# A change to a kernel

A Trainium2 kernel in raw Bass. Each change is traced through the code before it is run; then its result is given, and at the end why.

## The inputs

From the reference program:

~~~python
kernel_name = 'mk_metaformer_d1_conv_nchw128_8407f7'
_drawn_inputs = setup_inputs
def setup_inputs(seed: int = 0):
    np.random.seed(seed)
    _w = jnp.asarray
    def _rec_inputs():
        import jax
        import jax.numpy as jnp
        _gk = jax.random.key(seed)
        x = -8.268e-05 + 0.9999 * jax.random.normal(jax.random.fold_in(_gk, 1), (32, 128, 112, 112), jnp.float32)
        return x
    x = _rec_inputs()
    def _L0_conv_setup():
        import jax, jax.numpy as jnp
        import numpy as np
        from jax import lax
        STRIDE = (1, 1)
        PAD = ((1, 1), (1, 1))
        def ste_sign(x, alpha):
            q = jnp.sign(x)
            e = jnp.tanh(alpha * x)
            return lax.stop_gradient(q - e) + e
        def dwconv(x, w, channels):
            return lax.conv_general_dilated(x, w, window_strides=STRIDE, padding=PAD, dimension_numbers=('NCHW', 'OIHW', 'NCHW'), feature_group_count=channels)
        key = jax.random.key(seed)
        k1, k2 = jax.random.split(key)
        x = jax.random.normal(k1, (32, 128, 112, 112), dtype=jnp.float32)
        weight = jax.random.normal(k2, (128, 1, 3, 3), dtype=jnp.float32)
        alpha_x = jnp.ones((), dtype=jnp.float32)
        alpha_w = jnp.ones((), dtype=jnp.float32)
        return {'x': x, 'weight': weight, 'alpha_x': alpha_x, 'alpha_w': alpha_w}
    _L0_conv_all = _L0_conv_setup()
    _L0_conv_in = {k: v for k, v in _L0_conv_all.items() if k in ('weight', 'alpha_x', 'alpha_w', )}
    del _L0_conv_all
    def _L0_ffn_setup():
        import jax, jax.numpy as jnp
        import numpy as np
        BN_EPS = 1e-05
        key = jax.random.key(seed)
        k1, k2, k3 = jax.random.split(key, 3)
        B, T, I, H = (64, 2048, 128, 128)
        x = jax.random.normal(k1, (B, T, I), dtype=jnp.float32)
        W = jax.random.normal(k2, (H, I), dtype=jnp.float32) * (1.0 / np.sqrt(I))
        V = jnp.linalg.qr(jax.random.normal(k3, (H, H), dtype=jnp.float32))[0]
        gamma = jnp.ones((H,), dtype=jnp.float32)
        beta = jnp.zeros((H,), dtype=jnp.float32)
        return {'x': x, 'W': W, 'V': V, 'gamma': gamma, 'beta': beta}
    _L0_ffn_all = _L0_ffn_setup()
    _L0_ffn_in = {k: v for k, v in _L0_ffn_all.items() if k in ('W', 'V', 'gamma', 'beta', )}
    del _L0_ffn_all
    return {
        "x": x,
        "L0_conv_weight": _L0_conv_in["weight"],
        "L0_conv_alpha_x": _L0_conv_in["alpha_x"],
        "L0_conv_alpha_w": _L0_conv_in["alpha_w"],
        "L0_ffn_W": _L0_ffn_in["W"],
        "L0_ffn_V": _L0_ffn_in["V"],
        "L0_ffn_gamma": _L0_ffn_in["gamma"],
        "L0_ffn_beta": _L0_ffn_in["beta"],
    }
def setup_inputs(seed=0):
    import zlib
    import numpy as np
    out = dict(_drawn_inputs(seed))
    spreads = {'L0_ffn_gamma': (1.0, 0.6), 'L0_ffn_beta': (0.0, 2.0)}
    factors = {'L0_ffn_V': 2.853}
    for name, (base, spread) in spreads.items():
        noise = np.random.default_rng([zlib.crc32(name.encode()), seed]).standard_normal(out[name].shape)
        drawn = base * np.exp(spread * noise) if base else spread * noise
        out[name] = jnp.asarray(drawn.astype(out[name].dtype))
    for name, factor in factors.items():
        out[name] = (out[name] * factor).astype(out[name].dtype)
    return out
~~~

## The kernel

This version passes the check below. Parts that the changes do not touch are left out, as marked.

~~~python
from contextlib import ExitStack
import concourse.bass as bass
from concourse import mybir
F32 = mybir.dt.float32
F32R = mybir.dt.float32r
BF16 = mybir.dt.bfloat16
I32 = mybir.dt.int32
ACT = mybir.ActivationFunctionType
ALU = mybir.AluOpType
AX = mybir.AxisListType
NB, CH, HT, WD = 32, 128, 112, 112
TAPS = 3
CL, WR = 8, 16
# ... lines 14 to 27 stand in the diff
        return
    eng.wait_ge(sem, count)
def conv_phase(nc, x, weight, x2, stat2):
    with ExitStack() as ctx:
        def sb(name, shape, dt=F32):
            return ctx.enter_context(nc.sbuf_tensor(name, shape, dt))
        def ps(name, shape, dt=F32):
            return ctx.enter_context(nc.psum_tensor(name, shape, dt))
        def sem(name):
            return ctx.enter_context(nc.semaphore(name))
        X = sb("X", [128, XBUFS, CC, TN])
# ... lines 39 to 72 stand in the diff
        var1_eps = sem("var1_eps")
        xn_ready, hi_ready, sg_ready, lo_ready = sem("xn_ready"), sem("hi_ready"), sem("sg_ready"), sem("lo_ready")
        conv_done, d_ready, d_added = sem("conv_done"), sem("d_ready"), sem("d_added")
        sq2_ready, sq2_added, x2_ready = sem("sq2_ready"), sem("sq2_added"), sem("x2_ready")
        stat2_summed, stat2_ready, stat2_stored = sem("stat2_summed"), sem("stat2_ready"), sem("stat2_stored")
        block = ctx.enter_context(nc.Block())
        LOAD = 16 * CL * BG
        x_rows = x.rearrange("b (cl cc) h w -> b cl h cc w", cc=CC)
# ... lines 81 to 86 stand in the diff
                top, bottom = isinstance(q, int) and q == 0, isinstance(q, int) and q == BANDS - 1
                lo, hi = (1 if top else 0), (WR - 1 if bottom else WR)
                for cl in range(CL):
                    for b in range(BG):
                        dst = X[cl * WR + lo:cl * WR + hi, buf].rearrange("p c (b w) -> p c b w", b=BG)[:, :, b]
                        src = x_rows[bass.ds(g * BG + b, 1), cl]
                        sp.dma_start(dst, src[0, bass.ds(BR * q - 1 + lo, hi - lo)]).then_inc(x_loaded, 16)
            def store_tile(q, g, buf):
                for cl in range(CL):
                    for b in range(BG):
                        src = X[cl * WR + 1:cl * WR + 1 + BR, buf].rearrange("p c (b w) -> p c b w", b=BG)[:, :, b]
                        sp.dma_start(x2_rows[cl, bass.ds(q, 1), bass.ds(g * BG + b, 1)][0, 0], src).then_inc(x2_stored, 16)
            def store_stats(q, g):
                for s in range(2):
                    src = stat_out[1:1 + BR, s].rearrange("p (b w) -> p b w", b=BG)
                    sp.dma_start(stat2_rows[s, bass.ds(q, 1)][0, :, bass.ds(g * BG, BG)], src).then_inc(stat2_stored, 16)
            sp.wait_ge(x_cleared, 3)
            for cl in range(CL):
# ... lines 105 to 149 stand in the diff
            for dy in range(TAPS):
                pool.wait_ge(masks_ready, step)
                nc.gpsimd.affine_select(out=diag[:, dy], in_=diag[:, dy], compare_op=ALU.not_equal, fill=1.0,
                                        base=1 - dy, pattern=[[-1, 128]], channel_multiplier=1).then_inc(masks_ready, 1)
                step += 1
                for base, cm, pat in ((0, 1, [[-WR, CL], [0, WR]]), (WR - 1, -1, [[WR, CL], [0, WR]])):
                    pool.wait_ge(masks_ready, step)
                    nc.gpsimd.affine_select(out=diag[:, dy].rearrange("p (c r) -> p c r", r=WR),
                                            in_=diag[:, dy].rearrange("p (c r) -> p c r", r=WR),
                                            compare_op=ALU.is_ge, fill=0.0, base=base, pattern=pat,
                                            channel_multiplier=cm).then_inc(masks_ready, 1)
                    step += 1
                for ro in (0, WR - 1):
                    pool.wait_ge(masks_ready, step)
                    nc.gpsimd.memset(diag[:, dy].rearrange("p (c r) -> p c r", r=WR)[:, :, ro], 0.0).then_inc(masks_ready, 1)
                    step += 1
            nc.gpsimd.memset(same_row[:, :], 0.0).then_inc(masks_ready, 1)
            nc.gpsimd.memset(row_mask[:, :], 1.0).then_inc(masks_ready, 1)
            nc.gpsimd.memset(eps1[:, :], LN1_EPS).then_inc(masks_ready, 1)
            step += 3
            for k in range(1 - CL, CL):
                pool.wait_ge(masks_ready, step)
                nc.gpsimd.affine_select(out=same_row[:, :], in_=same_row[:, :], compare_op=ALU.not_equal, fill=1.0 / CH,
                                        base=k * WR, pattern=[[-1, 128]], channel_multiplier=1).then_inc(masks_ready, 1)
                step += 1
            for cl in range(CL):
                for q, r in ((0, 0), (BANDS - 1, WR - 1)):
                    pool.wait_ge(masks_ready, step)
                    nc.gpsimd.affine_select(out=row_mask[:, q:q + 1], in_=row_mask[:, q:q + 1], compare_op=ALU.not_equal,
                                            fill=0.0, base=-(cl * WR + r), pattern=[[0, 1]],
                                            channel_multiplier=1).then_inc(masks_ready, 1)
                    step += 1
            pool.wait_ge(masks_ready, step)
# ... lines 183 to 230 stand in the diff
            nc.scalar.activation(band_sg[:, :, :, :].rearrange("p c d m -> p (c d m)"),
# ... lines 232 to 308 stand in the diff
            for cc in range(CC):
                for dx in range(TAPS):
                    for dy in range(TAPS):
                        w1 = wcol[:, cc, dy * TAPS + dx:dy * TAPS + dx + 1]
                        if dy == 0:
                            i = nc.vector.tensor_scalar(full[:, cc, dx], diag[:, dy], w1, None, ALU.mult)
                        else:
                            dve.wait_ge(rstd_step, n)
                            i = nc.vector.scalar_tensor_tensor(full[:, cc, dx], diag[:, dy], w1, full[:, cc, dx],
                                                               ALU.mult, ALU.add)
                        i.then_inc(rstd_step, 1)
                        n += 1
            base = n
            dve.wait_ge(rstd_step, base)
            nc.vector.tensor_copy(band_hi[:, :, :, :].rearrange("p c d m -> p (c d m)"),
                                  full.rearrange("p c d m -> p (c d m)")).then_inc(full_ready, 1)
            dve.wait_ge(full_ready, 1)
            nc.vector.tensor_tensor(band_lo[:, :, :, :].rearrange("p c d m -> p (c d m)"),
                                    full.rearrange("p c d m -> p (c d m)"),
# ... lines 328 to 366 stand in the diff
                else:
# ... lines 368 to 468 stand in the diff
            tile(0, False, True, True)
            with pe.Fori(1, TILES - 2) as t:
                tile(pe.snap(t), True, True, True)
            tile(TILES - 2, True, True, False)
            tile(TILES - 1, True, False, False)
            sum_stats2(TILES - 1)
STEPS = 8
BLOCKS = WD // STEPS
QUAD = 4
IMG_GROUPS = 2
IMGS = NB // IMG_GROUPS
COLS = IMGS * BANDS
PARTS = 3
HALF = BLOCKS // 2
WINDOW_BUFS = 3
TOLERANCE = 2.0 ** -22
def rstd_phase(nc, stat2, rparts):
    with ExitStack() as ctx:
        def sb(name, shape, dt=F32):
            return ctx.enter_context(nc.sbuf_tensor(name, shape, dt))
        def sem(name):
            return ctx.enter_context(nc.semaphore(name))
        moments = sb("moments", [COLS, 2, IMG_GROUPS, BR, WD])
        rstd = sb("rstd", [COLS, IMG_GROUPS, BR, WD])
        work = sb("work", [COLS, IMG_GROUPS, BR, WD])
        ident = sb("ident_r", [128, 128])
        left = sb("left", [WD, BR * IMG_GROUPS, COLS])
        part = [sb(f"part{i}", [WD, BR * IMG_GROUPS, COLS], BF16) for i in range(PARTS)]
        per_bank = 512 // COLS
        banks = BR * IMG_GROUPS // per_bank
        turned = ctx.enter_context(nc.psum_tensor("turned", [WD, banks, per_bank, COLS], F32))
        loaded, ident_ready, squared, var_ready, seeded = (sem(n) for n in ("loaded", "ident_ready", "squared", "var_ready", "seeded"))
        step, rstd_ready, turned_ready, left_ready, parts_stored = (sem(n) for n in ("step", "rstd_done", "turned_ready", "left_ready", "parts_stored"))
        part_ready = sem("part_ready")
        block = ctx.enter_context(nc.Block())
        flat = lambda t: t.rearrange("p g r w -> p (g r w)")
        @block.sync
        def _(sp):
            src = stat2.rearrange("s r (g b) q w -> s g (b q) r w", g=IMG_GROUPS)
            for s in range(2):
                for g in range(IMG_GROUPS):
                    sp.dma_start(moments[:, s, g], src[s, g]).then_inc(loaded, 16)
            dst = rparts.rearrange("r g p j s c -> p (j s) (r g) c")
            for i in range(PARTS):
                sp.wait_ge(part_ready, 1 + i)
                sp.dma_start(dst[i], part[i][:, :, :]).then_inc(parts_stored, 16)
            sp.wait_ge(parts_stored, 16 * PARTS)
        @block.gpsimd
        def _(pool):
            nc.gpsimd.memset(ident[:, :], 0.0).then_inc(ident_ready, 1)
            pool.wait_ge(ident_ready, 1)
            nc.gpsimd.affine_select(out=ident[:, :], in_=ident[:, :], compare_op=ALU.not_equal, fill=1.0, base=0,
                                    pattern=[[-1, 128]], channel_multiplier=1).then_inc(ident_ready, 1)
        @block.scalar
        def _(act):
# ... lines 524 to 571 left out
    for part in range(PARTS):
# ... lines 573 to 576 left out
def statistics_phase(nc, x2, rparts, W, V, gamma, beta, wT, vT, bias_q):
    with ExitStack() as ctx:
        def sb(name, shape, dt=F32):
            return ctx.enter_context(nc.sbuf_tensor(name, shape, dt))
        def sem(name):
            return ctx.enter_context(nc.semaphore(name))
        quads = WD // QUAD
        total = BR * IMG_GROUPS * quads
        X = sb("X_stat", [128, IMG_GROUPS, COLS, WD])
        R = sb("R_stat", [128, IMG_GROUPS, BLOCKS, COLS], BF16)
# ... lines 587 to 646 left out
        def _(dve):
# ... lines 648 to 656 left out
            def body(row, g, j, first):
                for i in range(2):
# ... lines 659 to 663 left out
                    src = X[:, g, :, bass.ds(j * STEPS + i * QUAD, QUAD)].rearrange("p c s -> p s c")
# ... lines 665 to 717 left out
def scan_phase(nc, x2, rparts, wT, vT, bias_q, out):
    with ExitStack() as ctx:
        def sb(name, shape, dt=F32):
            return ctx.enter_context(nc.sbuf_tensor(name, shape, dt))
        def sem(name):
            return ctx.enter_context(nc.semaphore(name))
        X = sb("X_scan", [128, WINDOW_BUFS, COLS, WD])
        R = sb("R_scan", [128, WINDOW_BUFS, BLOCKS, COLS], BF16)
        T = sb("T_scan", [128, IMG_GROUPS, 2, QUAD, COLS])
        Y = sb("Y", [128, IMG_GROUPS, STEPS, COLS])
# ... lines 728 to 735 left out
        both = range(IMG_GROUPS)
# ... lines 737 to 757 left out
        def run_bodies(eng, u, parity, groups, then, body, before_last=None):
            def place(u, parity, g, b):
                window = (u + 1 - g) // 2
                return (IMG_GROUPS * window + g) % WINDOW_BUFS, (parity + 1 - g) % 2 * HALF + b
# ... lines 762 to 796 left out
        def one_by_one_sync(sp):
            src = x2.rearrange("c r b q w -> r q c b w")
            dst = out.rearrange("b c (q r) w -> q r c b w", r=BR)
            def row(n, q, r):
                before, through = sp.snap(n * 16 + 16), sp.snap((n + 1) * BLOCKS + 1)
# ... lines 802 to 821 left out
        def one_by_one_vector(dve):
            nc.vector.memset(y_seq[:, STEPS - 1], 0.0).then_inc(q_y, 1)
            nc.vector.memset(small[:, 3:4], 0.0).then_inc(q_added, 1)
            def body(m, n, q, j):
                part = x_row[:, :, bass.ds(j * STEPS, STEPS)]
# ... lines 827 to 850 left out
        def _(sp):
            sp.wait_ge(pick_ready, 1)
            for g in both:
                src, half = x2_win[BR - 1, g], WD // 2
# ... lines 855 to 860 left out
            def window_through(w, g, refill):
                held = (lambda v: v) if isinstance(w, int) else sp.snap
                buf = held((IMG_GROUPS * w + g) % WINDOW_BUFS)
# ... lines 864 to 866 left out
                if not isinstance(w, int) or w > 0:
                    for b in range(IMGS):
                        src = X[:, bass.ds(buf, 1), b * BANDS:(b + 1) * BANDS][:, 0]
# ... lines 870 to 923 left out
        def _(dve):
            def scale(g, m_next, place, i):
                buf, j = place
                wait(dve, spread_done[g], 2 * m_next + i + 1)
                src = X[:, buf, :, bass.ds(j * STEPS + i * QUAD, QUAD)].rearrange("p c s -> p s c")
                nc.vector.tensor_tensor(T[:, g, i], src, RB[:, g, i], ALU.mult).then_inc(scaled[g], 1)
            def add_states(g, m, place, i):
                buf, j = place
                wait(dve, y_ready[g], m * STEPS + (i + 1) * QUAD)
                part = X[:, buf, :, bass.ds(j * STEPS + i * QUAD, QUAD)]
# ... lines 934 to 941 left out
            def unit(u, parity, groups, then):
                run_bodies(dve, u, parity, groups, then, body, lambda: wait_window(dve, u, parity, then))
                if isinstance(u, int) and u < IMG_GROUPS:
                    last = Y[:, u, STEPS - 1]
# ... lines 946 to 974 left out
        def _(pe):
            def spread(g, place, i, half):
                buf, j = place
# ... lines 978 to 1016 left out
def build(nc, x, conv_weight, W, V, gamma, beta, out):
    x2 = nc.dram_tensor("x2", (CH, BR, NB, BANDS, WD), F32, kind="Internal").ap()
    stat2 = nc.dram_tensor("stat2", (2, BR, NB, BANDS, WD), F32, kind="Internal").ap()
# ... lines 1020 to 1024 left out
        bias = ctx.enter_context(nc.sbuf_tensor("bias", [128, 1], F32))
# ... lines 1026 to 1046 left out
~~~

## The check

Each version is built for the chip and then run in the instruction-level simulator with its race detector on. The run must end, and the outputs must be finite and agree with the reference within bounds. A version can fail by a data race, a semaphore race, a deadlock, NaN or inf, wrong values, a read of memory that it has not written, or a refusal by the build. The simulator fills memory that was never written with NaN and refuses most reads of bytes that still belong to an earlier tile.

## Change 1, to the kernel above

~~~diff
--- before.py
+++ after.py
@@ -14,14 +14,17 @@
 CC = CH // CL
 BR = WR - 2
 BANDS = HT // BR
-BG = 4
+BG = 2
 GROUPS = NB // BG
 TILES = BANDS * GROUPS
 TN = BG * WD
-PAIRS = CC // 2
+SC = 4
+SLOTS = CC // SC
+BC = 2
+BANKS = SC // BC
 PITCH = WD + 2
-LEAD = 1
-XBUFS = 3
+LEAD = 2
+XBUFS = 6
 LN1_EPS, LN2_EPS, BN_EPS = 1e-6, 1e-5, 1e-5
 def wait(eng, sem, count):
     if isinstance(count, int) and count <= 0:
@@ -39,34 +42,36 @@
         band_hi = sb("band_hi", [128, CC, TAPS, 128], F32R)
         band_lo = sb("band_lo", [128, CC, TAPS, 128], F32R)
         band_sg = sb("band_sg", [128, CC, TAPS, 128], F32R)
-        xn = sb("xn", [128, 2, 2, TN])
-        xn_hi = sb("xn_hi", [128, 2, 2, BG, PITCH], F32R)
-        xn_lo = sb("xn_lo", [128, 2, 2, BG, PITCH], F32R)
-        xn_sg = sb("xn_sg", [128, 2, 2, BG, PITCH], F32R)
-        acc_sq1 = sb("acc_sq1", [128, 2, TN])
-        acc_sq2 = sb("acc_sq2", [128, 2, TN])
-        acc_d = sb("acc_d", [128, 2, TN])
+        xn = sb("xn", [128, 2, SC, TN])
+        xn_hi = sb("xn_hi", [128, 2, SC, BG, PITCH], F32R)
+        xn_lo = sb("xn_lo", [128, 2, SC, BG, PITCH], F32R)
+        xn_sg = sb("xn_sg", [128, 2, SC, BG, PITCH], F32R)
+        acc_sq1 = sb("acc_sq1", [128, SC, TN])
+        acc_sq2 = sb("acc_sq2", [128, SC, TN])
+        acc_d = sb("acc_d", [128, SC, TN])
         mean1 = sb("mean1", [128, XBUFS, TN])
-        rstd1 = sb("rstd1", [128, TN])
+        rstd1 = sb("rstd1", [128, 2, TN])
+        guess = sb("guess", [128, TN])
         newton = sb("newton", [128, TN])
         stat_out = sb("stat_out", [WR, 2, TN])
         same_row = sb("same_row", [128, 128])
         masks = sb("masks", [128, BANDS + 1])
         row_mask = masks[:, 0:BANDS]
         eps1 = masks[:, BANDS:BANDS + 1]
-        conv = ps("conv", [128, 2, 512])
-        sq = ps("sq", [128, 2, 512])
-        sq2b = ps("sq2b", [128, 2, 512])
-        stats = ps("stats", [128, 2, 512])
-        full = X[:, 2].rearrange("p c n -> p (c n)")[:, 0:CC * TAPS * 128].rearrange(
-            "p (c d m) -> p c d m", c=CC, d=TAPS)
-        diag = X[:, 1].rearrange("p c n -> p (c n)")[:, 0:TAPS * 128].rearrange("p (d m) -> p d m", m=128)
-        wcol = X[:, 1].rearrange("p c n -> p (c n)")[:, TAPS * 128:TAPS * 128 + CC * TAPS * TAPS].rearrange(
-            "p (c k) -> p c k", c=CC)
+        conv = ps("conv", [128, BANKS, 512])
+        sq = ps("sq", [128, BANKS, 512])
+        sq2b = ps("sq2b", [128, BANKS, 512])
+        stats = ps("stats", [128, 2, 2, 256])
+        mean_sum, var_sum, stats2_sum = stats[:, 0, 0, 0:TN], stats[:, 1, 0, 0:TN], stats[:, :, 1, 0:TN]
+        spare = X[:, 2:XBUFS].rearrange("p x c n -> p (x c n)")
+        diag = spare[:, 0:TAPS * 128].rearrange("p (d m) -> p d m", m=128)
+        wcol = spare[:, TAPS * 128:TAPS * 128 + CC * TAPS * TAPS].rearrange("p (c k) -> p c k", c=CC)
+        full_at = CC * TN
+        full = spare[:, full_at:full_at + CC * TAPS * 128].rearrange("p (c d m) -> p c d m", c=CC, d=TAPS)
         x_loaded, x2_stored = sem("x_loaded"), sem("x2_stored")
         w_loaded, masks_ready, full_ready = sem("w_loaded"), sem("masks_ready"), sem("full_ready")
         band_ready, pads_zero = sem("band_ready"), sem("pads_zero")
-        x_cleared = sem("x_cleared")
+        x_cleared, tile_in = sem("x_cleared"), sem("tile_in")
         mean1_summed, mean1_ready = sem("mean1_summed"), sem("mean1_ready")
         centered, sq1_ready, sq1_added = sem("centered"), sem("sq1_ready"), sem("sq1_added")
         var1_summed, seed_ready, rstd_step, rstd_ready = sem("var1_summed"), sem("seed_ready"), sem("rstd_step"), sem("rstd_ready")
@@ -81,6 +86,19 @@
         x2_rows = x2.rearrange("(cl cc) r b q w -> cl q b r cc w", cc=CC)
         stat2_rows = stat2.rearrange("s r b q w -> s q r b w")
         flat = lambda t: t.rearrange("p a b -> p (a b)")
+        def lead_of(t, k, has_next, has_next2):
+            s = k + LEAD
+            if s < SLOTS:
+                return (t + 1, s) if has_next else None
+            return (t + 2, s - SLOTS) if has_next2 else None
+        def before(t, k, by, has_prev):
+            if k >= by:
+                return t, k - by
+            return (t - 1, SLOTS + k - by) if has_prev else None
+        def following(t, k, has_next):
+            if k + 1 < SLOTS:
+                return t, k + 1
+            return (t + 1, 0) if has_next else None
         @block.sync
         def _(sp):
             def load_tile(q, g, buf):
@@ -105,45 +123,52 @@
                 src = weight[cl * CC:(cl + 1) * CC].rearrange("c o i j -> o (c i j)")
                 sp.dma_start(wcol[cl * WR:(cl + 1) * WR].rearrange("p c k -> p (c k)"),
                              src.broadcast_to([WR, CC * TAPS * TAPS])).then_inc(w_loaded, 16)
-            load_tile(0, 0, 0)
-            sp.wait_ge(band_ready, 2)
-            sp.wait_ge(mean1_summed, 1)
-            load_tile(0, 1, 1)
-            sp.wait_ge(mean1_summed, 2)
-            load_tile(0, 2, 2)
+            for n in range(XBUFS - 1):
+                if n == 2:
+                    sp.wait_ge(band_ready, 2)
+                load_tile(0, n, n)
+                if n < XBUFS - 2:
+                    sp.wait_ge(x_loaded, (n + 1) * LOAD)
+                    sp.sem_inc(tile_in, 1)
             def wait_then_address(sem, count):
                 wait(sp, sem, count)
                 sp.wait_ge(band_ready, 2)
             def step(t, q, g, load_q, load_g):
                 def held(value):
                     return value if isinstance(value, int) else sp.snap(value)
-                buf = held(t % XBUFS)
-                x2_count, stat2_count = held((t + 1) * PAIRS), held(t + 1)
-                summed_count, stored_count = held(t + XBUFS), held((t + 1) * LOAD)
+                buf, load_buf = held(t % XBUFS), held((t + XBUFS - 1) % XBUFS)
+                x2_count, stat2_count = held((t + 1) * SLOTS), held(t + 1)
+                loaded_count, stored_count = held((t + XBUFS - 1) * LOAD), held(t * LOAD)
+                if not isinstance(t, int) or t + XBUFS - 1 <= TILES:
+                    wait(sp, x_loaded, loaded_count)
+                    sp.sem_inc(tile_in, 1)
+                wait_then_address(x2_stored, stored_count)
                 if load_q is not None:
-                    wait_then_address(mean1_summed, summed_count)
+                    load_tile(load_q, load_g, load_buf)
                 wait_then_address(x2_ready, x2_count)
                 store_tile(q, g, buf)
                 wait_then_address(stat2_ready, stat2_count)
                 store_stats(q, g)
-                if load_q is not None:
-                    wait_then_address(x2_stored, stored_count)
-                    load_tile(load_q, load_g, buf)
-            ahead = GROUPS - XBUFS
-            for t in range(ahead):
-                step(t, 0, t, 0, t + XBUFS)
-            with sp.Fori(ahead, TILES - GROUPS - XBUFS) as t:
+            def place(n):
+                return (n // GROUPS, n % GROUPS) if n < TILES else (None, None)
+            ahead = XBUFS - 1
+            peeled = GROUPS - ahead
+            for t in range(peeled):
+                step(t, 0, t, *place(t + ahead))
+            with sp.Fori(peeled, TILES - GROUPS - ahead) as t:
                 t = sp.snap(t)
-                step(t, t // GROUPS, t % GROUPS, (t + XBUFS) // GROUPS, (t + XBUFS) % GROUPS)
-            for t in range(TILES - GROUPS - XBUFS, TILES):
-                n = t + XBUFS
-                step(t, t // GROUPS, t % GROUPS, *((n // GROUPS, n % GROUPS) if n < TILES else (None, None)))
+                step(t, t // GROUPS, t % GROUPS, (t + ahead) // GROUPS, (t + ahead) % GROUPS)
+            with sp.Fori(TILES - GROUPS - ahead, TILES - ahead) as t:
+                t = sp.snap(t)
+                step(t, t // GROUPS, t % GROUPS, BANDS - 1, t - (TILES - GROUPS - ahead))
+            for t in range(TILES - ahead, TILES):
+                step(t, *place(t), None, None)
             sp.wait_ge(x2_stored, TILES * LOAD)
             sp.wait_ge(stat2_stored, TILES * 32)
         @block.gpsimd
         def _(pool):
-            nc.gpsimd.memset(X[:, 1], 0.0).then_inc(masks_ready, 1)
-            nc.gpsimd.memset(X[:, 2, CC - 3:CC], 0.0).then_inc(x_cleared, 1)
+            nc.gpsimd.memset(X[:, 2:4], 0.0).then_inc(masks_ready, 1)
+            nc.gpsimd.memset(X[:, 4:XBUFS], 0.0).then_inc(x_cleared, 1)
             pool.wait_ge(masks_ready, 1)
             nc.gpsimd.memset(newton[:, 0:1], 0.0).then_inc(x_cleared, 1)
             step = 1
@@ -183,48 +208,46 @@
             for ring in (xn_hi, xn_lo, xn_sg):
                 for side in (0, PITCH - 1):
                     nc.gpsimd.memset(ring[:, :, :, :, side].bitcast(F32), 0.0).then_inc(pads_zero, 1)
+            def mean_of(t):
+                return mean1[:, t % XBUFS].unsqueeze(1).broadcast_to([128, SC, TN])
             def center(t, k):
                 if k == 0:
                     wait(pool, mean1_ready, t + 1)
-                part = X[:, t % XBUFS, 2 * k:2 * k + 2]
-                nc.gpsimd.tensor_tensor(part, part, mean1[:, t % XBUFS].unsqueeze(1).broadcast_to([128, 2, TN]),
-                                        ALU.subtract).then_inc(centered, 1)
+                part = X[:, t % XBUFS, SC * k:SC * (k + 1)]
+                nc.gpsimd.tensor_tensor(part, part, mean_of(t), ALU.subtract).then_inc(centered, 1)
             def low_part(t, k):
-                n = t * PAIRS + k
+                n = t * SLOTS + k
                 wait(pool, hi_ready, n + 1)
-                wait(pool, conv_done, 2 * (n - 1))
-                nc.gpsimd.tensor_tensor(xn_lo[:, k % 2, :, :, 1:1 + WD], xn[:, k % 2].rearrange("p c (b w) -> p c b w", b=BG),
-                                        xn_hi[:, k % 2, :, :, 1:1 + WD].bitcast(F32), ALU.subtract).then_inc(lo_ready, 1)
+                wait(pool, conv_done, BANKS * (n - 1))
+                for c in range(SC):
+                    i = nc.gpsimd.tensor_tensor(xn_lo[:, k % 2, c, :, 1:1 + WD], xn[:, k % 2, c].rearrange("p (b w) -> p b w", b=BG),
+                                                xn_hi[:, k % 2, c, :, 1:1 + WD].bitcast(F32), ALU.subtract)
+                i.then_inc(lo_ready, 1)
             def add_mean(t, k):
-                n = t * PAIRS + k
+                n = t * SLOTS + k
                 wait(pool, d_added, n + 1)
                 wait(pool, sq2_ready, n + 1)
-                part = X[:, t % XBUFS, 2 * k:2 * k + 2]
-                nc.gpsimd.tensor_tensor(part, part, mean1[:, t % XBUFS].unsqueeze(1).broadcast_to([128, 2, TN]),
-                                        ALU.add).then_inc(x2_ready, 1)
+                part = X[:, t % XBUFS, SC * k:SC * (k + 1)]
+                nc.gpsimd.tensor_tensor(part, part, mean_of(t), ALU.add).then_inc(x2_ready, 1)
             def tile(t, has_prev, has_next, has_next2):
-                for k in range(PAIRS):
-                    s = k + LEAD
-                    if s < PAIRS:
-                        if has_next:
-                            center(t + 1, s)
-                    elif has_next2:
-                        center(t + 2, s - PAIRS)
-                    low_part(t, k)
-                    if k > 0:
-                        add_mean(t, k - 1)
-                    elif has_prev:
-                        add_mean(t - 1, PAIRS - 1)
-            for k in range(PAIRS):
+                for k in range(SLOTS):
+                    for work, at in ((low_part, following(t, k, has_next)),
+                                     (center, lead_of(t, k, has_next, has_next2)),
+                                     (add_mean, before(t, k, 2, has_prev))):
+                        if at is not None:
+                            work(*at)
+            for k in range(SLOTS):
                 center(0, k)
             for k in range(LEAD):
                 center(1, k)
+            low_part(0, 0)
             tile(0, False, True, True)
             with pool.Fori(1, TILES - 2) as t:
                 tile(pool.snap(t), True, True, True)
             tile(TILES - 2, True, True, False)
             tile(TILES - 1, True, False, False)
-            add_mean(TILES - 1, PAIRS - 1)
+            add_mean(TILES - 1, SLOTS - 2)
+            add_mean(TILES - 1, SLOTS - 1)
         @block.scalar
         def _(act):
             act.wait_ge(full_ready, 1)
@@ -232,77 +255,77 @@
                                  full.rearrange("p c d m -> p (c d m)"), ACT.Sign).then_inc(band_ready, 1)
             def copy_mean(t):
                 wait(act, mean1_summed, t + 1)
-                wait(act, x2_ready, (t - XBUFS + 1) * PAIRS)
-                nc.scalar.activation(mean1[:, t % XBUFS], stats[:, 0, 0:TN], ACT.Copy).then_inc(mean1_ready, 1)
+                wait(act, x2_ready, (t - 3) * SLOTS + 1)
+                nc.scalar.activation(mean1[:, t % XBUFS], mean_sum, ACT.Copy).then_inc(mean1_ready, 1)
             def square1(t, k):
-                n = t * PAIRS + k
+                n = t * SLOTS + k
                 wait(act, centered, n + 1)
                 wait(act, sq1_added, n)
-                nc.scalar.activation(sq[:, :, 0:TN], X[:, t % XBUFS, 2 * k:2 * k + 2], ACT.Square).then_inc(sq1_ready, 1)
+                nc.scalar.activation(sq[:, :, 0:BC * TN], X[:, t % XBUFS, SC * k:SC * (k + 1)].rearrange(
+                    "p (b c) n -> p b (c n)", b=BANKS), ACT.Square).then_inc(sq1_ready, 1)
             def seed(t):
                 wait(act, var1_summed, t + 1)
-                nc.scalar.activation(stats[:, 1, 0:TN], stats[:, 1, 0:TN], ACT.Identity, bias=eps1[:, 0:1]).then_inc(var1_eps, 1)
+                nc.scalar.activation(var_sum, var_sum, ACT.Identity, bias=eps1[:, 0:1]).then_inc(var1_eps, 1)
                 wait(act, var1_eps, t + 1)
-                wait(act, xn_ready, t * PAIRS)
-                nc.scalar.activation(rstd1[:, :], stats[:, 1, 0:TN], ACT.Abs_reciprocal_sqrt).then_inc(seed_ready, 1)
+                nc.scalar.activation(guess[:, :], var_sum, ACT.Abs_reciprocal_sqrt).then_inc(seed_ready, 1)
                 wait(act, seed_ready, 2 * t + 1)
-                nc.scalar.activation(newton[:, :], rstd1[:, :], ACT.Square).then_inc(seed_ready, 1)
-            def split(t, k):
-                n = t * PAIRS + k
+                nc.scalar.activation(newton[:, :], guess[:, :], ACT.Square).then_inc(seed_ready, 1)
+            def high_part(t, k):
+                n = t * SLOTS + k
                 wait(act, xn_ready, n + 1)
-                wait(act, conv_done, 2 * (n - 1))
-                src = xn[:, k % 2].rearrange("p c (b w) -> p c b w", b=BG)
-                for c in range(2):
-                    i = nc.scalar.activation(xn_hi[:, k % 2, c, :, 1:1 + WD], src[:, c], ACT.Copy)
+                wait(act, conv_done, BANKS * (n - 1))
+                for c in range(SC):
+                    i = nc.scalar.activation(xn_hi[:, k % 2, c, :, 1:1 + WD], xn[:, k % 2, c].rearrange("p (b w) -> p b w", b=BG), ACT.Copy)
                 i.then_inc(hi_ready, 1)
-                for c in range(2):
-                    i = nc.scalar.activation(xn_sg[:, k % 2, c, :, 1:1 + WD], src[:, c], ACT.Sign)
+            def signs(t, k):
+                for c in range(SC):
+                    i = nc.scalar.activation(xn_sg[:, k % 2, c, :, 1:1 + WD], xn[:, k % 2, c].rearrange("p (b w) -> p b w", b=BG), ACT.Sign)
                 i.then_inc(sg_ready, 1)
             def square2(t, k):
-                n = t * PAIRS + k
-                wait(act, d_ready, 2 * n + 2)
+                n = t * SLOTS + k
+                wait(act, d_ready, BANKS * (n + 1))
                 wait(act, sq2_added, n)
-                nc.scalar.activation(sq2b[:, :, 0:TN], X[:, t % XBUFS, 2 * k:2 * k + 2], ACT.Square).then_inc(sq2_ready, 1)
+                nc.scalar.activation(sq2b[:, :, 0:BC * TN], X[:, t % XBUFS, SC * k:SC * (k + 1)].rearrange(
+                    "p (b c) n -> p b (c n)", b=BANKS), ACT.Square).then_inc(sq2_ready, 1)
             def copy_stats(t):
                 wait(act, stat2_summed, t + 1)
+                wait(act, var1_summed, min(t + 3, TILES) if isinstance(t, int) else t + 3)
                 wait(act, stat2_stored, 32 * t)
-                nc.scalar.activation(stat_out[:, :, :], stats[0:WR, :, 0:TN], ACT.Copy).then_inc(stat2_ready, 1)
+                nc.scalar.activation(stat_out[:, :, :], stats2_sum[0:WR], ACT.Copy).then_inc(stat2_ready, 1)
             def tile(t, has_prev, has_next, has_next2):
-                for k in range(PAIRS):
-                    s = k + LEAD
-                    split(t, k)
-                    if s < PAIRS:
-                        if has_next:
-                            square1(t + 1, s)
-                    elif has_next2:
-                        square1(t + 2, s - PAIRS)
-                    if k > 0:
-                        square2(t, k - 1)
-                    elif has_prev:
-                        square2(t - 1, PAIRS - 1)
+                for k in range(SLOTS):
+                    if k == 1 and has_next2:
+                        copy_mean(t + 2)
+                    if following(t, k, has_next) is not None:
+                        high_part(*following(t, k, has_next))
+                        signs(*following(t, k, has_next))
                     if k == 2 and has_prev:
                         copy_stats(t - 1)
-                    if k == 6 and has_next2:
-                        copy_mean(t + 2)
-                    if k == 7 and has_next:
+                    if k == 2 and has_next:
                         seed(t + 1)
+                    for work, at in ((square1, lead_of(t, k, has_next, has_next2)),
+                                     (square2, before(t, k, 1, has_prev))):
+                        if at is not None:
+                            work(*at)
             copy_mean(0)
-            for k in range(PAIRS):
+            for k in range(SLOTS):
                 square1(0, k)
             copy_mean(1)
             seed(0)
             for k in range(LEAD):
                 square1(1, k)
+            high_part(0, 0)
+            signs(0, 0)
             tile(0, False, True, True)
             with act.Fori(1, TILES - 2) as t:
                 tile(act.snap(t), True, True, True)
             tile(TILES - 2, True, True, False)
             tile(TILES - 1, True, False, False)
-            square2(TILES - 1, PAIRS - 1)
+            square2(TILES - 1, SLOTS - 1)
             copy_stats(TILES - 1)
         @block.vector
         def _(dve):
-            nc.vector.memset(X[:, 0], 0.0).then_inc(x_cleared, 1)
+            nc.vector.memset(X[:, 0:2], 0.0).then_inc(x_cleared, 1)
             dve.wait_ge(w_loaded, 16 * CL)
             dve.wait_ge(masks_ready, 1 + 5 * TAPS)
             n = 0
@@ -328,39 +351,42 @@
                                     band_hi[:, :, :, :].rearrange("p c d m -> p (c d m)").bitcast(F32),
                                     ALU.subtract).then_inc(band_ready, 1)
             dve.wait_ge(masks_ready, 1 + 5 * TAPS + 3 + 2 * CL - 1 + 2 * CL)
+            def banks(tensor):
+                return tensor.rearrange("p (b c) n -> p b (c n)", b=BANKS)
             def add_square1(t, k):
-                n = t * PAIRS + k
+                n = t * SLOTS + k
                 wait(dve, sq1_ready, n + 1)
                 if k == 0:
                     wait(dve, var1_summed, t)
-                    nc.vector.tensor_copy(acc_sq1[:, :, :], sq[:, :, 0:TN]).then_inc(sq1_added, 1)
+                    nc.vector.tensor_copy(banks(acc_sq1[:, :, :]), sq[:, :, 0:BC * TN]).then_inc(sq1_added, 1)
                 else:
                     wait(dve, sq1_added, n)
-                    nc.vector.tensor_tensor(acc_sq1[:, :, :], acc_sq1[:, :, :], sq[:, :, 0:TN], ALU.add).then_inc(sq1_added, 1)
+                    nc.vector.tensor_tensor(banks(acc_sq1[:, :, :]), banks(acc_sq1[:, :, :]), sq[:, :, 0:BC * TN],
+                                            ALU.add).then_inc(sq1_added, 1)
             def finish_rstd(t, q):
                 wait(dve, seed_ready, 2 * t + 2)
-                nc.vector.tensor_tensor(newton[:, :], newton[:, :], stats[:, 1, 0:TN], ALU.mult).then_inc(rstd_step, 1)
+                nc.vector.tensor_tensor(newton[:, :], newton[:, :], var_sum, ALU.mult).then_inc(rstd_step, 1)
                 wait(dve, rstd_step, base + 2 * t + 1)
                 nc.vector.tensor_scalar(newton[:, :], newton[:, :], -0.5, 1.5, ALU.mult, ALU.add).then_inc(rstd_step, 1)
                 wait(dve, rstd_step, base + 2 * t + 2)
-                nc.vector.scalar_tensor_tensor(rstd1[:, :], rstd1[:, :], row_mask[:, bass.ds(q, 1)], newton[:, :],
+                nc.vector.scalar_tensor_tensor(rstd1[:, t % 2], guess[:, :], row_mask[:, bass.ds(q, 1)], newton[:, :],
                                                ALU.mult, ALU.mult).then_inc(rstd_ready, 1)
             def normalize(t, k):
-                n = t * PAIRS + k
+                n = t * SLOTS + k
                 wait(dve, rstd_ready, t + 1)
                 wait(dve, sg_ready, n - 1)
                 wait(dve, lo_ready, n - 1)
-                nc.vector.tensor_tensor(xn[:, k % 2], X[:, t % XBUFS, 2 * k:2 * k + 2],
-                                        rstd1[:, :].unsqueeze(1).broadcast_to([128, 2, TN]), ALU.mult).then_inc(xn_ready, 1)
-            def add_conv(t, k, c):
-                n = 2 * (t * PAIRS + k) + c
-                part = X[:, t % XBUFS, 2 * k + c]
+                nc.vector.tensor_tensor(xn[:, k % 2], X[:, t % XBUFS, SC * k:SC * (k + 1)],
+                                        rstd1[:, t % 2].unsqueeze(1).broadcast_to([128, SC, TN]), ALU.mult).then_inc(xn_ready, 1)
+            def add_conv(t, k, bank):
+                n = BANKS * (t * SLOTS + k) + bank
+                part = X[:, t % XBUFS, SC * k + BC * bank:SC * k + BC * (bank + 1)].rearrange("p c n -> p (c n)")
                 wait(dve, conv_done, n + 1)
-                nc.vector.tensor_tensor(part, part, conv[:, c, 0:TN], ALU.add).then_inc(d_ready, 1)
+                nc.vector.tensor_tensor(part, part, conv[:, bank, 0:BC * TN], ALU.add).then_inc(d_ready, 1)
             def sum_d(t, k):
-                n = t * PAIRS + k
-                part = X[:, t % XBUFS, 2 * k:2 * k + 2]
-                wait(dve, d_ready, 2 * n + 2)
+                n = t * SLOTS + k
+                part = X[:, t % XBUFS, SC * k:SC * (k + 1)]
+                wait(dve, d_ready, BANKS * (n + 1))
                 if k == 0:
                     wait(dve, stat2_summed, t)
                     nc.vector.tensor_scalar(acc_d[:, :, :], part, 1.0, None, ALU.mult).then_inc(d_added, 1)
@@ -368,101 +394,107 @@
                     wait(dve, d_added, n)
                     nc.vector.tensor_tensor(acc_d[:, :, :], acc_d[:, :, :], part, ALU.add).then_inc(d_added, 1)
             def add_square2(t, k):
-                n = t * PAIRS + k
+                n = t * SLOTS + k
                 wait(dve, sq2_ready, n + 1)
                 if k == 0:
-                    nc.vector.tensor_copy(acc_sq2[:, :, :], sq2b[:, :, 0:TN]).then_inc(sq2_added, 1)
+                    wait(dve, stat2_summed, t)
+                    nc.vector.tensor_copy(banks(acc_sq2[:, :, :]), sq2b[:, :, 0:BC * TN]).then_inc(sq2_added, 1)
                 else:
                     wait(dve, sq2_added, n)
-                    nc.vector.tensor_tensor(acc_sq2[:, :, :], acc_sq2[:, :, :], sq2b[:, :, 0:TN], ALU.add).then_inc(sq2_added, 1)
+                    nc.vector.tensor_tensor(banks(acc_sq2[:, :, :]), banks(acc_sq2[:, :, :]), sq2b[:, :, 0:BC * TN],
+                                            ALU.add).then_inc(sq2_added, 1)
             def tile(t, q_next, has_prev, has_next, has_next2):
-                for k in range(PAIRS):
-                    s = k + LEAD
-                    normalize(t, k)
-                    before = (t, k - 1) if k >= 1 else (t - 1, PAIRS - 1) if has_prev else None
-                    before2 = (t, k - 2) if k >= 2 else (t - 1, PAIRS + k - 2) if has_prev else None
-                    if before is not None:
-                        add_conv(*before, 0)
-                    if before2 is not None:
-                        add_square2(*before2)
-                    if s < PAIRS:
-                        if has_next:
-                            add_square1(t + 1, s)
-                    elif has_next2:
-                        add_square1(t + 2, s - PAIRS)
-                    if before is not None:
-                        add_conv(*before, 1)
-                        sum_d(*before)
-                if has_next:
-                    finish_rstd(t + 1, q_next)
-            for k in range(PAIRS):
+                for k in range(SLOTS):
+                    done = before(t, k, 1, has_prev)
+                    ahead, stat = following(t, k, has_next), lead_of(t, k, has_next, has_next2)
+                    if ahead is not None:
+                        normalize(*ahead)
+                    if done is not None:
+                        add_conv(*done, 0)
+                        add_conv(*done, 1)
+                    if stat is not None:
+                        add_square1(*stat)
+                    if done is not None:
+                        sum_d(*done)
+                        add_square2(*done)
+                    if k == 2 and has_next:
+                        finish_rstd(t + 1, q_next)
+            for k in range(SLOTS):
                 add_square1(0, k)
             finish_rstd(0, 0)
             for k in range(LEAD):
                 add_square1(1, k)
+            normalize(0, 0)
             tile(0, 0, False, True, True)
             with dve.Fori(1, TILES - 2) as t:
                 t = dve.snap(t)
                 tile(t, dve.snap((t + 1) // GROUPS), True, True, True)
             tile(TILES - 2, BANDS - 1, True, True, False)
             tile(TILES - 1, None, True, False, False)
-            for c in range(2):
-                add_conv(TILES - 1, PAIRS - 1, c)
-            sum_d(TILES - 1, PAIRS - 1)
-            add_square2(TILES - 1, PAIRS - 2)
-            add_square2(TILES - 1, PAIRS - 1)
+            for bank in range(BANKS):
+                add_conv(TILES - 1, SLOTS - 1, bank)
+            sum_d(TILES - 1, SLOTS - 1)
+            add_square2(TILES - 1, SLOTS - 1)
         @block.tensor
         def _(pe):
             pe.wait_ge(masks_ready, 1 + 5 * TAPS + 3 + 2 * CL - 1)
-            def sum_mean(t, first, last):
-                if first == 0:
-                    wait(pe, x_loaded, (t + 1) * LOAD)
-                    wait(pe, stat2_ready, t - 2)
-                for c in range(first, last):
-                    i = nc.tensor.matmul(stats[:, 0, 0:TN], same_row[:, :], X[:, t % XBUFS, c], start=c == 0, stop=c == CC - 1)
-                if last == CC:
+            def sum_mean(t, part):
+                if part == 0:
+                    wait(pe, tile_in, t + 1)
+                    wait(pe, mean1_ready, t)
+                    wait(pe, stat2_ready, t - 3)
+                for c in range(part * CC // 2, (part + 1) * CC // 2):
+                    i = nc.tensor.matmul(mean_sum, same_row[:, :], X[:, t % XBUFS, c], start=c == 0, stop=c == CC - 1)
+                if part == 1:
                     i.then_inc(mean1_summed, 1)
             def sum_var(t):
-                wait(pe, sq1_added, (t + 1) * PAIRS)
-                wait(pe, stat2_ready, t - 1)
-                for c in range(2):
-                    i = nc.tensor.matmul(stats[:, 1, 0:TN], same_row[:, :], acc_sq1[:, c], start=c == 0, stop=c == 1)
+                wait(pe, sq1_added, (t + 1) * SLOTS)
+                wait(pe, rstd_ready, t)
+                wait(pe, stat2_ready, t - 2)
+                for c in range(SC):
+                    i = nc.tensor.matmul(var_sum, same_row[:, :], acc_sq1[:, c], start=c == 0, stop=c == SC - 1)
                 i.then_inc(var1_summed, 1)
             def sum_stats2(t):
-                wait(pe, sq2_added, (t + 1) * PAIRS)
-                wait(pe, d_added, (t + 1) * PAIRS)
-                wait(pe, mean1_ready, min(t + 3, TILES) if isinstance(t, int) else t + 3)
+                wait(pe, sq2_added, (t + 1) * SLOTS)
+                wait(pe, d_added, (t + 1) * SLOTS)
+                wait(pe, stat2_ready, t)
+                wait(pe, mean1_ready, min(t + 4, TILES) if isinstance(t, int) else t + 4)
                 wait(pe, rstd_ready, min(t + 2, TILES) if isinstance(t, int) else t + 2)
-                for c in range(2):
-                    nc.tensor.matmul(stats[:, 0, 0:TN], same_row[:, :], acc_d[:, c], start=c == 0, stop=c == 1)
-                for c in range(2):
-                    i = nc.tensor.matmul(stats[:, 1, 0:TN], same_row[:, :], acc_sq2[:, c], start=c == 0, stop=c == 1)
+                for c in range(SC):
+                    nc.tensor.matmul(stats2_sum[:, 0], same_row[:, :], acc_d[:, c], start=c == 0, stop=c == SC - 1)
+                for c in range(SC):
+                    i = nc.tensor.matmul(stats2_sum[:, 1], same_row[:, :], acc_sq2[:, c], start=c == 0, stop=c == SC - 1)
                 i.then_inc(stat2_summed, 1)
             def convolve(t, k):
-                n = t * PAIRS + k
+                n = t * SLOTS + k
                 wait(pe, sg_ready, n + 1)
                 wait(pe, lo_ready, n + 1)
-                for c in range(2):
-                    wait(pe, d_ready, 2 * n + c - 1)
+                for c in range(SC):
+                    bank, at = c // BC, c % BC * TN
+                    if c % BC == 0:
+                        wait(pe, d_ready, BANKS * (n - 1) + bank + 1)
                     todo = [(m, ring, dx) for dx in range(TAPS)
                             for m, ring in ((band_sg, xn_hi), (band_sg, xn_lo), (band_hi, xn_sg), (band_lo, xn_sg))]
                     for j, (m, ring, dx) in enumerate(todo):
-                        i = nc.tensor.matmul(conv[:, c, 0:TN], m[:, 2 * k + c, dx], ring[:, k % 2, c, :, dx:dx + WD],
+                        i = nc.tensor.matmul(conv[:, bank, at:at + TN], m[:, SC * k + c, dx], ring[:, k % 2, c, :, dx:dx + WD],
                                              start=j == 0, stop=j == len(todo) - 1)
-                    i.then_inc(conv_done, 1)
+                    if c % BC == BC - 1:
+                        i.then_inc(conv_done, 1)
             def tile(t, has_prev, has_next, has_next2):
-                for k in range(PAIRS):
+                for k in range(SLOTS):
                     convolve(t, k)
-                    if k == 0 and has_prev:
+                    if k == 1 and has_prev:
                         sum_stats2(t - 1)
-                    if has_next2 and k in (4, 5):
-                        sum_mean(t + 2, (k - 4) * CC // 2, (k - 3) * CC // 2)
-                    if k == PAIRS - 1 - LEAD and has_next:
+                    if has_next2 and k == 0:
+                        sum_mean(t + 2, 0)
+                        sum_mean(t + 2, 1)
+                    if k == 1 and has_next:
                         sum_var(t + 1)
-            sum_mean(0, 0, CC)
-            sum_var(0)
-            pe.wait_ge(mean1_ready, 1)
-            sum_mean(1, 0, CC)
+            for t in range(2):
+                for part in range(2):
+                    sum_mean(t, part)
+                if t == 0:
+                    sum_var(0)
             pe.wait_ge(band_ready, 2)
             pe.wait_ge(full_ready, 1)
             pe.wait_ge(pads_zero, 6)
~~~

### Trace

1. Hunks in order.
- Constants: `BG` 4→2, so `GROUPS`=16, `TILES`=128, `TN`=224. `PAIRS` (8 pairs) becomes `SLOTS`=4 of `SC`=4 channels, `BC`=2, `BANKS`=2. `LEAD`=2, `XBUFS`=6.
- Buffers: the xn rings, accumulators, `rstd1` (2 slots), new `guess`, and PSUM `stats` as [2,2,256] are reshaped; `diag`, `wcol`, `full` move into X[2..5]; new semaphore `tile_in`.
- Helpers `lead_of`, `before`, `following`.
- Sync: preload of five tiles, `tile_in` increments, load of t+5 inside step t.
- Pool: new memsets, `low_part` as four instructions, new order. Scalar: new order, `guess`. Vector: new order, acc_sq2 wait. Tensor: new waits, two channels per conv bank.

2. Space. X is 6·16·224·4 = 86016 bytes; the three bands 73728; xn 7168; rings 3·7296 = 21888; accumulators 10752; mean1 5376; rstd1 1792; guess 896; newton 896; stat_out 1792; same_row 512; masks 36. The sum is 210852, below about 208 KiB, and 1792 less than before the change. PSUM: conv, sq, sq2b and stats take two banks each, eight in all. A 448-column conv or sq row and a 2·256 stats row each stay inside one 512-word bank.

3. Setup region. `spare` has 14336 words. `diag`+`wcol` use 528 of X[2]; `full` runs from 3584 to 9728, in X[3] and X[4]. Is any of it written before its memset finishes? X[2:4] raises `masks_ready`, and the newton memset comes after `pool.wait_ge(masks_ready, 1)`. So `x_cleared`≥3 covers all six buffers, and `w_loaded` follows it. DVE writes `full` after `w_loaded`. Tiles 0 and 1 go to X[0], X[1]; tile 2 waits `band_ready`≥2, after both the Sign and the subtraction have read `full`. The unloaded halo rows therefore hold finite data, and `row_mask` zeroes them.

4. Sync counts, `LOAD`=256. Preload leaves `tile_in`=4 with tile 4 in flight. Step 0 waits 5·256, then increments to 5. Step t waits (t+5)·256, exactly the loads issued so far, so early completions of a later DMA cannot fill the count. The last increment is at t=123: 4+124 = 128. Totals of 32768 match the earlier 64·512. The load in step t targets (t+5)%6 = (t−1)%6 after `x2_stored`≥256t, all stores through t−1. The ranges 0..10, 11..106, 107..122, 123..127 load tiles 5..15, 16..111, 112..127, none. The third uses `BANDS - 1` with g from 0, so the bottom row is cut correctly.

5. Per-engine order for a middle tile t:
- PE: conv(t,0), mean(t+2), conv(t,1), stats2(t−1), var(t+1), conv(t,2), conv(t,3).
- ACT: high(t,1), sq1(t+1,2), sq2(t−1,3); copy_mean(t+2), high(t,2), sq1(t+1,3), sq2(t,0); high(t,3), copy_stats(t−1), seed(t+1), sq1(t+2,0), sq2(t,1); high(t+1,0), sq1(t+2,1), sq2(t,2).
- DVE: one normalize ahead, add_conv one behind, finish_rstd(t+1) at the end of k=2.
- Pool: low one ahead, center a tile and two slots ahead, add_mean two behind.

6. Can these wait in a cycle? DVE sum_d(t,0) waits `stat2_summed`≥t. That needs PE stats2(t−1), after conv(t,1), whose `d_ready` comes from add_conv(t,0), earlier on DVE. It also needs `mean1_ready`≥t+3, from copy_mean(t+2); that needs `x2_ready`≥4(t−1)+1, add_mean(t−1,0) in the preceding tile. add_square1(t+1,3), standing before sum_d, needs only high(t,2) and center(t+1,3), which need conv(t,0). copy_stats(t−1) waits `var1_summed`≥t+2; var(t+1) needs sq1_added 4(t+2), supplied at k=1, before ACT reaches k=2. The cycle does not form.

7. Prologue: mean(0), four squares, var(0), mean(1), copy_mean(1), seed(0), finish_rstd(0), normalize(0,0), high(0,0), low(0,0), tile 0. Each wait has its producer earlier. Tail: stats2(125) waits mean1_ready 128, reached by copy_mean(127) in tile 125. copy_stats(125..127) wait var1_summed 128, reached in tile 126. Final stats2(127) waits stat2_ready 127, from copy_stats(126). No count exceeds its total, and no loop count goes negative at t=1 (copy_stats waits 0).

8. Stats bank 0 (mean_sum with stats2 first half). mean(t) waits `mean1_ready`≥t and `stat2_ready`≥t−3; the last stats2 before it is t−4, copied at count t−3. stats2(t−1) then waits mean1_ready t+3. Closed both ways.

9. Stats bank 1 (var_sum with stats2 second half) is the harder one: PE, ACT and DVE all use it. var(t+1) follows stats2(t−1); could copy_stats(t−1) read at the same time? It waits `var1_summed`≥t+2, so no. Could DVE finish_rstd(t+1) overlap copy_stats(t−1)? ACT is FIFO, copy_stats precedes seed(t+1), and DVE waits `seed_ready`. The next copy_stats(t) waits stats2(t), which waits rstd_ready t+2. The next PE access in tile t+1 waits `stat2_ready`≥t. All pairs are ordered.

10. Does var's start destroy stats2 sums not yet copied? The Trainium skill's PSUM page says the flag clears bits over the bank, not data, and the stats2 group is already complete. The same holds for the two sequential groups in each conv bank; mean's two parts run without another group between them.

11. Rings. normalize n waits sg and lo at n−1, freeing xn of n−2. high and low wait conv_done 2(n−1), convs through n−2. conv bank b waits d_ready 2(n−1)+b+1, the precise previous reader. `SLOTS` is even, so k%2 equals n%2.

12. `low_part` increments only on its fourth Pool instruction. Each Q7 core takes its own partitions in FIFO order, and completion joins all cores, so the last covers the earlier three. None reads another's output.

13. `guess` and `newton` rewrite: seed(t) follows var(t), which waits `rstd_ready`≥t. `rstd1[:, t % 2]` is overwritten after normalize of t−2 on the same engine, already consumed by the `sg_ready` chain. acc_sq1 waits var1_summed; acc_d and acc_sq2 wait stat2_summed. mean1 slot t%6 was last read for t−6, far below the x2_ready count.

14. add_mean waits d_added and sq2_ready; add_conv waits conv_done, which follows normalize through xn_ready and sg_ready, and square1 is finished through the rstd chain. Operands: each DVE instruction has one PSUM input, Pool has none, shapes [2,448] and [2,112] agree.

15. Weighing. No fault was found. The riskiest new access is copy_stats reading bank 1 beside var(t+1), closed by `wait(act, var1_summed, ... t + 3)`. Residual risk lies in builder details of `sem_inc` and register use, which the printed lines do not settle. The forecast is a pass.

Verdict before the run: it passes the check (chance of passing: 85 in 100).

### Result

The version passed the check.

## Why change 1 passed

A near version failed with a data race:

~~~text
PsumBankConflict: PSUM bank conflict (core 0): Activation READ(stats) and the earlier PE WRITE(stats) both use PSUM bank 7, partitions 0-31, and nothing orders them: the earlier instruction is PE instruction #372 and engine Activation is only synchronized with PE instructions through #368.
Prior Instruction I-3727 :  PE Matmult out=[dt.float32@stats_set+512:[[1024, 128], [1, 224]]] in=[dt.float32@acc_sq1_set+672:[[896, 128], [1, 224]], dt.float32@same_row_set:[[128, 128], [1, 128]]] start_tensor_calc=False stop_tensor_calc=True tile_size=(128, 128) tile_position=(0, 0)  update:S[var1_summed]++1
[cut]
~~~

From that version to this one (the hunks that bear on the fault; 3 others are left out):

~~~diff
--- before.py
+++ after.py
@@ -290,19 +290,22 @@
             def copy_stats(t):
                 wait(act, stat2_summed, t + 1)
+                wait(act, var1_summed, min(t + 3, TILES) if isinstance(t, int) else t + 3)
                 wait(act, stat2_stored, 32 * t)
                 nc.scalar.activation(stat_out[:, :, :], stats2_sum[0:WR], ACT.Copy).then_inc(stat2_ready, 1)
             def tile(t, has_prev, has_next, has_next2):
                 for k in range(SLOTS):
-                    if k == 2 and has_next2:
+                    if k == 1 and has_next2:
                         copy_mean(t + 2)
-                    for work, at in ((high_part, following(t, k, has_next)), (signs, following(t, k, has_next)),
-                                     (square1, lead_of(t, k, has_next, has_next2)),
+                    if following(t, k, has_next) is not None:
+                        high_part(*following(t, k, has_next))
+                        signs(*following(t, k, has_next))
+                    if k == 2 and has_prev:
+                        copy_stats(t - 1)
+                    if k == 2 and has_next:
+                        seed(t + 1)
+                    for work, at in ((square1, lead_of(t, k, has_next, has_next2)),
                                      (square2, before(t, k, 1, has_prev))):
                         if at is not None:
                             work(*at)
-                    if k == 1 and has_prev:
-                        copy_stats(t - 1)
-                    if k == 2 and has_next:
-                        seed(t + 1)
             copy_mean(0)
             for k in range(SLOTS):
~~~

The weakest place is the second bank of `stats`: `var_sum` and `stats2_sum[:, 1]` are disjoint columns of one bank. On PE, `sum_stats2(t - 1)` is followed at once by `sum_var(t + 1)`. `copy_stats(t - 1)` reads the `stats2_sum` columns of both banks, so waiting on `stat2_summed` alone would let the read meet the variance matmuls.

The near version's `copy_stats` had only that wait on PE's work; its other wait, on `stat2_stored`, is for the store. Its message names Activation READ(stats) against PE #372, the matmul at `stats_set+512` from `acc_sq1_set+672`, channel 3, the last of `sum_var`. Activation was synchronized only through #368. Four variance matmuls lie between, so #368 is likely the last matmul of `sum_stats2`.

The passing version adds `wait(act, var1_summed, min(t + 3, TILES) if isinstance(t, int) else t + 3)`. For `copy_stats(t - 1)` this is t+2, the completion of `sum_var(t + 1)`. The copy also moved from the end of k == 1 to k == 2; both places stand after `square1(t + 1, 3)`, issued at k = 1. That square feeds `sum_var(t + 1)`; the new wait placed before it on the same queue would likely deadlock (not run). `seed(t + 1)` follows the copy on ACT, and DVE waits for `seed_ready`, so DVE's read is later too.

The deciding rule is in the message and on the Trainium skill's PSUM page: two engines on one bank and quadrant must be ordered, even at different addresses.

On a chip. No chip run of this version is shown, and a pass in the simulator leaves that open.

The trace in hindsight. The forecast was right. Step 9 decided it, naming the exact pair of the near version's message.

Step 6 is false in "needs only high(t,2) and center(t+1,3)": on ACT, `copy_mean(t + 2)` also stands before `square1(t + 1, 3)`, so `sum_mean(t + 2)` and `x2_ready` count too. The no-cycle finding still holds, since those come after `convolve(t, 0)` and from `add_mean(t - 1, 0)`.

Step 14 is false in "each DVE instruction has one PSUM input": `normalize` and `sum_d` have none; at most one is the fact.

The byte sum 210852, the load ranges and the tail counts recount correctly. The pass settles in the simulator the doubt of step 15 about `sem_inc` and register use.

To carry over. When reductions are packed into different columns of one PSUM bank, check every engine's access to that bank against the next group's matmuls, and check that the wait which orders them stands after the work on the same queue that feeds those matmuls.
